# A change to a kernel

A Trainium2 kernel in raw Bass. Each change is traced through the code before it is run; then its result is given, and at the end why.

## The inputs

From the reference program:

~~~python
kernel_name = 'mk_decoder_preln_d1_seqx_r8_d90bc3'
~~~

The reference program's inputs, by name, type and shape:

~~~text
x: float32 [64, 64, 128]
ctx_1024: float32 [64, 64, 128]
L0_attn_W_DQ: float32 [128, 32]
L0_attn_b_DQ: float32 [32]
L0_attn_W_UQ: float32 [32, 1024]
L0_attn_b_UQ: float32 [1024]
L0_attn_W_DKV: float32 [128, 32]
L0_attn_b_DKV: float32 [32]
L0_attn_W_UK: float32 [32, 1024]
L0_attn_b_UK: float32 [1024]
L0_attn_W_UV: float32 [32, 1024]
L0_attn_b_UV: float32 [1024]
L0_attn_W_QR: float32 [32, 256]
L0_attn_b_QR: float32 [256]
L0_attn_W_KR: float32 [128, 32]
L0_attn_b_KR: float32 [32]
L0_attn_W_O: float32 [1024, 128]
L0_attn_b_O: float32 [128]
L0_xattn_Wg: float32 [128, 8]
L0_xattn_bg: float32 [8]
L0_xattn_W1: float32 [8, 128, 512]
L0_xattn_b1: float32 [8, 512]
L0_xattn_W2: float32 [8, 512, 128]
L0_xattn_b2: float32 [8, 128]
L0_ffn_gate_w: float32 [32, 128]
L0_ffn_gate_bias: float32 [32]
L0_ffn_w_gate: float32 [32, 64, 128]
L0_ffn_w_up: float32 [32, 64, 128]
L0_ffn_w_down: float32 [32, 128, 64]
L0_ffn_sh_gate: float32 [128, 128]
L0_ffn_sh_up: float32 [128, 128]
L0_ffn_sh_down: float32 [128, 128]
~~~

## The kernel

This version passes the check below. Parts that the changes do not touch are left out, as marked.

~~~python
import math
from contextlib import ExitStack
import concourse.bass as bass
from concourse import mybir
F32 = mybir.dt.float32
F32R = mybir.dt.float32r
ALU = mybir.AluOpType
ACT = mybir.ActivationFunctionType
AX = mybir.AxisListType
ds = bass.ds
P = 128
T, D = 4096, 128
NT = T // P
ST = 512
NS = T // ST
TPS = ST // P
S = 64
SPT = P // S
H, DK, DC, DR = 8, 128, 32, 32
QR = DC + 1
KV = DC + DR
KS = 3 * DC + 2
KLOW = slice(2 * DC, KS - 1)
E1, F1 = 8, 512
FB = F1 // P
# ... lines 26 to 29 left out
GR, GE, TOPG = 8, 4, 4
NG = NC2 // 4 * 3 + 1
NP = 4
DEPTH = 6
RAWS = 4
SCALE2 = 2.5
EPS = 1e-5
SM_SCALE = 1.0 / math.sqrt(DK + DR)
HUGE = 1e30
LAG = (4, 3)
HLAG = (1, 1)
NB = (4, 6)
RB = 3
GATE_BANKS = ((0, 1, 4, 5), (0, 1))
SLOTS = (dict(accS=4, tp=6, x2=7, trstd=10, txn=13, txT_ps=15, txT=16, lg=17, sc=19,
# ... lines 45 to 47 left out
def since(p, buffers, chunks):
    if p >= buffers:
        return buffers
    before = max(q for q in range(chunks) if q % buffers == p % buffers)
    return p + chunks - before
class Chain:
    def __init__(self, eng, sem, per=0):
        self.eng, self.sem, self.per, self.base, self.k = eng, sem, per, 0, 0
    def round(self, j):
        self.base, self.k = j * self.per, 0
    def done(self, ins):
        self.k += 1
        ins.then_inc(self.sem, 1)
        self.eng.wait_ge(self.sem, self.base + self.k)
    def end(self):
        assert self.k == self.per, (self.k, self.per)
def decoder_kernel(nc, x, ctx_in, W_DQ, b_DQ, W_UQ, b_UQ, W_DKV, b_DKV, W_UK, b_UK, W_UV, b_UV, W_QR, b_QR,
                   W_KR, b_KR, W_O, b_O, Wg, bg, W1, b1, W2, b2, gate_w, gate_bias, w_gate, w_up, w_down,
                   sh_gate, sh_up, sh_down, out):
    def tiles(ap):
        return ap.rearrange("b s d -> (b s) d").rearrange("(t p) d -> p t d", p=P)
    def row(ap):
        return ap.rearrange("(o n) -> o n", o=1)
    def col(ap):
        return ap.rearrange("(n o) -> n o", o=1)
    x_v, out_v, ctx_v = tiles(x), tiles(out), tiles(ctx_in)
    with ExitStack() as stack:
        def allocator(st):
            return lambda name, shape, dt=F32: st.enter_context(nc.sbuf_tensor(name, shape, dt))
        sb = allocator(stack)
        bank = [stack.enter_context(nc.psum_tensor(f"bank{i}", [P, 512], F32)) for i in range(8)]
# ... lines 79 to 89 left out
        before = sb("before", [P, GR, GR])
# ... lines 91 to 99 left out
        with ExitStack() as outer:
            sb = allocator(outer)
            GA = sb("GA", [P, H, KS], F32R)
            GB = sb("GB", [KV + 2, H, KS], F32R)
# ... lines 104 to 108 left out
            bkv = sb("bkv", [2 * KV, 1])
            cqz = sb("cqz", [KS, 2, TPS, SPT, P], F32R)
            kvB = sb("kvB", [KV + 2, 2, ST], F32R)
            vh, vl = (sb(n, [P, 2, TPS * SPT, 2, 2, DC], F32R) for n in ("vh", "vl"))
            lgt, pick, pick2 = (sb(n, [P, NT, E1]) for n in ("lgt", "pick", "pick2"))
            best, key, wsum = (sb(n, [P, NT, 1]) for n in ("best", "key", "wsum"))
# ... lines 115 to 141 left out
            with ExitStack() as st:
# ... lines 143 to 146 left out
                kvS = a("kvS", [2 * KV, 2, ST], F32R)
                ckvD = a("ckvD", [DC, TPS * SPT, 2, S])
                kF = a("kF", [KS, 2, ST])
                kst = a("kst", [KS, 2, H, P], F32R)
                smax = a("smax", [P, NP, H, 1])
                sm = a("sm", [P, NP, H * S])
                rden = a("rden", [P, NP, H, 1])
                ph, pl = (a(n, [P, H * S], F32R) for n in ("ph", "pl"))
# ... lines 155 to 176 left out
        def hidden(k, part, p):
            b = p % NB[k]
            if k == 0:
                return hidden1[part][:, b, :]
            return (W2h, W2l)[part][:, b * FB:(b + 1) * FB, :].rearrange("p b d -> p (b d)")
        def gate_bank(k, p):
            return bank[GATE_BANKS[k][p % len(GATE_BANKS[k])]]
        def sem(name):
            return stack.enter_context(nc.semaphore(name))
# ... lines 186 to 201 left out
        A = {n: sem("at_" + n) for n in (
            "xn xb xnT_ps xnh xnl cq_ps cqh cq kv_ps kvh kv v_ps vh v k_ps kh kl kvB s_ps sm exp p pT_ps ph pl "
            "u_ps uh ul o_ps x1 mvs max sum rden").split()}
        F = [{n: sem(f"f{k}_{n}") for n in (
            "up gate bc act m1 t hh hl dn acc accS tp x2 pstat prstd pxn pxT_ps fxh fxl chl c_ps cT chain tchain "
            "tstat trstd txn txT_ps txT lg sc").split()} for k in (1, 2)]
        s_out = sem("out_done")
        N_SMALL = 16 * (4 + 3 + 1 + 2 + 3 + 4 + 2 + 6)
        NCH = (NC1, NC2)
        def f2_dst(g):
            if g < NG - 1:
                hi, lo = ((Gh, Gl), (Uh, Ul), (Dh, Dl))[g // 4]
                c = g % 4 * 4
                return [(hi[:, c:c + 4, :], lo[:, c:c + 4, :], slice(0, 4))]
            return [(hi[:, NP2:NC2, :], lo[:, NP2:NC2, :], slice(n, n + 1))
                    for n, (hi, lo) in enumerate(((Gh, Gl), (Uh, Ul), (Dh, Dl)))]
        def f2_bank(g):
            return bank[6 + g % 2][:, :].rearrange("p (a b) -> p a b", a=4)
        def apart(dve):
            dve.memset(spare[:, :], 0.0)
        def supertile(n, s):
            return (n - s) // TPS + s // TPS if isinstance(n, int) else pair_of[0] * 2 + s // TPS
        pair_of = [None]
        def tokens(ap, b):
            return ap.rearrange("p (k b s) -> p k b s", b=SPT, s=S)[:, :, b, :]
        def attention(eng, slot, head_stage, slot_rest, after=None, at_end=None, reads_head=False,
                      early_head=False):
            tiles = 2 * TPS
            mr_parity = lambda s: (1 + (s - 1) // TPS) % 2
            def body(j, first=False, last=False):
                pair_of[0] = j
                for s in range(tiles):
                    n = j * tiles + s
                    live = lambda n, back: not (first and s < back)
                    ahead = not (last and s >= TPS)
                    m = 2 * j + 1 + s // TPS
                    if reads_head:
# ... lines 239 to 241 left out
                        if has and early:
                            head_stage(mr, mr_parity(s), stage)
                        slot(n, s, live, None)
                        if has and not early:
                            head_stage(mr, mr_parity(s), stage)
                        slot_rest(n, s, live, None)
                    else:
                        m = m if ahead else None
                        slot(n, s, live, m)
                        if ahead and s % TPS < TPS - 1:
                            head_stage(m, (1 + s // TPS) % 2, s % TPS)
                        slot_rest(n, s, live, m if s % TPS == TPS - 1 else None)
                        if ahead and s % TPS == TPS - 1:
                            head_stage(m, (1 + s // TPS) % 2, s % TPS)
# ... lines 256 to 270 left out
            def load_ctx(i):
                sp.dma_start(cst[:, i % 2, :, :], ctx_v[:, i * TPS:(i + 1) * TPS, :]).then_inc(s_ctx[i % 2], 16)
            def load_raw(g):
                w, e = (w_gate, w_up, w_down)[g // 4], slice(g % 4 * 8, g % 4 * 8 + 8)
                if g < 8:
                    dst, src = raw[:, g % RAWS, :, :], w[e].rearrange("e i h -> (e i) h").rearrange(
                        "(j p) h -> p j h", p=P)
                else:
                    dst = raw[:, g % RAWS, :, :].rearrange("p b h -> p (b h)").rearrange("p (e i) -> p e i", e=8)
                    src = w[e].rearrange("e h i -> h e i")
                sp.dma_start(dst, src).then_inc(s_raw[g % RAWS], 16)
# ... lines 282 to 318 left out
        def _(pool):
            ch = Chain(pool, s_pchain)
            def split(high, low, src):
                ch.done(pool.tensor_scalar(high, src, 1.0, 0.0, ALU.mult, ALU.add))
                return pool.tensor_tensor(low, src, high.bitcast(F32), ALU.subtract)
# ... lines 324 to 358 left out
            def split_w(n):
                pool.wait_ge(s_stage[n % 2], 16 * (n // 2 + 1))
                wh, wl = (W1h, W1l) if n < E1 else (W2h, W2l)
                c = n % E1 * FB
                split(wh[:, c:c + FB, :].rearrange("p b d -> p (b d)"), wl[:, c:c + FB, :].rearrange("p b d -> p (b d)"),
                      stage[:, n % 2, :]).then_inc(s_split, 1)
            pool.wait_ge(s_obias, 1)
            def add_obias(m):
                pool.wait_ge(A["xn"], m + 1)
                xs = x_all[:, ds(m * TPS, TPS), :]
                pool.tensor_tensor(xs, xs, obias[:, :].unsqueeze(1).to_broadcast([P, TPS, D]), ALU.add)\
                    .then_inc(A["xb"], 1)
                pool.wait_ge(A["xb"], m + 1)
            def low_keys(n, s, half):
                pool.wait_ge(A["kh"], 2 * n + half + 1)
                at = kst[KLOW, s % 2, 4 * half:4 * half + 4, :].rearrange("p h t -> p (h t)")
                pool.tensor_tensor(at, kF[KLOW, half, :], at.bitcast(F32), ALU.subtract).then_inc(A["kl"], 1)
                pool.wait_ge(A["kl"], 2 * n + half + 1)
            def copy_kv(m, q):
                pool.wait_ge(A["kvh"], m + 1)
                kv = kvS[0:KV, q, :].bitcast(F32)
                pool.tensor_tensor(kvB[0:KV, q, :], kv, one[0:KV, :].to_broadcast([KV, ST]), ALU.mult).then_inc(A["kvB"], 1)
                pool.wait_ge(A["kvB"], m + 1)
# ... lines 382 to 394 left out
            def normalise_p(n, s):
                pool.wait_ge(A["rden"], n + 1)
                at = sm[:, s % NP, :].rearrange("p (h t) -> p h t", h=H)
                pool.tensor_tensor(at, at, rden[:, s % NP, :, :].to_broadcast([P, H, S]), ALU.mult)\
                    .then_inc(A["p"], 1)
                pool.wait_ge(A["p"], n + 1)
# ... lines 401 to 406 left out
            def rstd(f, stat, name, mv, j):
                pool.wait_ge(f[stat], j + 1)
                pool.tensor_tensor(mv[:, :, 1], mv[:, :, 1], meps[:, :], ALU.add).then_inc(f[name], 1)
                pool.wait_ge(f[name], 2 * j + 1)
                pool.tensor_tensor(mv[:, :, 1], mv[:, :, 1], mhalf[:, 0:TPS], ALU.pow).then_inc(f[name], 1)
# ... lines 412 to 416 left out
                def body(i, first=False, last=False):
                    for p in range(chunks):
                        if k == 0 and first and p % FB == 0:
                            split_w(E1 + p // FB)
                        if k == 0 and not first and p == slots["trstd"]:
                            rstd(f, "tstat", "trstd", mvt, i - 1)
                        if not last and p == slots["prstd"]:
                            rstd(f, "pstat", "prstd", mvp, i + 1)
                        pool.wait_ge(f["hh"], i * chunks + p + 1)
                        pool.tensor_tensor(hidden(k, 1, p), t_s[:, p % RB, :], hidden(k, 0, p).bitcast(F32),
                                           ALU.subtract).then_inc(f["hl"], 1)
# ... lines 428 to 435 left out
        def _(act):
            def copy(dst, src):
                return act.activation(dst, src, ACT.Copy)
            for dst, b in ((wq_a, b_UQ), (wk_a, b_UK), (wv_a, b_UV)):
                act.dma_start(dst[DC:QR, :, :], b.rearrange("(o h k) -> o h k", o=1, h=H)).then_inc(s_small, 16)
            wkv_v = wkv_f[:, :].rearrange("p (r k) -> p r k", r=2)
            small = [(wdq_f[:, :].rearrange("p (r c) -> p r c", r=3), W_DQ.unsqueeze(1).to_broadcast([P, 3, DC])),
                     (wkv_v[:, :, 0:DC], W_DKV.unsqueeze(1).to_broadcast([P, 2, DC])),
                     (wkv_v[:, :, DC:KV], W_KR.unsqueeze(1).to_broadcast([P, 2, DR]))]
            small += [(bq[r * DC:(r + 1) * DC, :], col(b_DQ)) for r in range(3)]
            small += [(bkv[r * KV:r * KV + DC, :], col(b_DKV)) for r in range(2)]
            small += [(bkv[r * KV + DC:(r + 1) * KV, :], col(b_KR)) for r in range(2)]
            small += [(wqr_a[0:DC, :, DC:2 * DC], W_QR.rearrange("c (h r) -> c h r", h=H)),
                      (wqr_a[DC:QR, :, DC:2 * DC], b_QR.rearrange("(o h r) -> o h r", o=1, h=H)),
                      (wg_a[:, :], Wg), (bo_row[:, :], row(b_O)),
                      (brow[:, :], row(bg)), (gbrow[:, :], row(gate_bias)),
                      (b1f[:, :], b1.rearrange("e (b p) -> (e b) p", p=P)), (gwf[:, :], gate_w)]
            for dst, src in small:
                act.dma_start(dst, src).then_inc(s_small, 16)
            act.wait_ge(s_zero, 1)
            for half in range(2):
                act.dma_start(b2f[half * E2:half * E2 + 2 * E1:2, :], b2).then_inc(s_b2in, 16)
            act.wait_ge(s_rows, 1)
            copy(gbias[:, :], bank[7][:, 64:64 + E2])
            copy(bgb[:, :], bank[7][:, 128:128 + E1])
            copy(b1T[:, :], bank[6][:, 0:NC1])
            copy(gwT[:, :], bank[6][:, 128:128 + E2]).then_inc(s_rowsS, 1)
            heads = [bank[3 + n][:, 0:H * QR].rearrange("p (h c) -> p h c", h=H) for n in range(3)]
            act.wait_ge(s_hps, 1)
            copy(hq[:, :, 0:3 * DC].rearrange("p h (r c) -> p h r c", r=3),
                 heads[0][:, :, 0:DC].unsqueeze(2).to_broadcast([P, H, 3, DC]))
            copy(hq[:, :, 3 * DC:KS], heads[0][:, :, DC:QR].to_broadcast([P, H, 2])).then_inc(s_hT, 1)
            act.wait_ge(s_hps, 2)
            copy(hk[:, :, :], heads[1]).then_inc(s_hT, 1)
            act.wait_ge(s_hps, 3)
            act.wait_ge(s_consts, 8)
            for j in range(2):
                for r in range(2):
                    copy(hv[:, j:H:2, r, j, :], heads[2][:, j:H:2, 0:DC])
            copy(hvb[:, :, :], heads[2][:, :, DC:QR]).then_inc(s_hT, 1)
            act.wait_ge(s_gps, 1)
            for half in range(2):
                gp = bank[3 + half][0:QR, 0:4 * KS].rearrange("p (h c) -> p h c", h=4)
                hs = slice(4 * half, 4 * half + 4)
                copy(gt[0:DC, hs, :], gp[0:DC, :, :])
                copy(kbh[DC:QR, hs, :], gp[DC:QR, :, :])
            qr = bank[5][DC:2 * DC, 0:H * QR].rearrange("p (h c) -> p h c", h=H)
            copy(gt[DC:2 * DC, :, 0:3 * DC].rearrange("p h (r c) -> p h r c", r=3),
                 qr[:, :, 0:DC].unsqueeze(2).to_broadcast([DC, H, 3, DC]))
            copy(gt[DC:2 * DC, :, 3 * DC:KS], qr[:, :, DC:QR].to_broadcast([DC, H, 2])).then_inc(s_gt, 1)
            act.wait_ge(s_gps, 2)
            copy(Novh[:, :, :], bank[7][:, :].rearrange("p (k d) -> p k d", k=H // 2)).then_inc(s_G, 1)
            for i in range(NS):
                act.wait_ge(s_ctp, i + 1)
                copy(cxT[i % 2], bank[i % 2][:, :]).then_inc(s_cxT, 1)
            act.wait_ge(s_ops, 1)
            copy(obias[:, :], bank[6][:, 384:384 + D]).then_inc(s_obias, 1)
            def head_stage(m, q, stage):
                if stage == 0:
                    act.wait_ge(A["xnT_ps"], m + 1)
                    copy(xnh[:, :], bank[1][:, :]).then_inc(A["xnh"], 1)
                if stage == 1:
                    act.wait_ge(A["cq_ps"], m + 1)
                    for b in range(SPT):
                        ins = act.activation(cqz[0:3 * DC, q, :, b, b * S:(b + 1) * S],
                                             tokens(bank[1][0:3 * DC, :], b), ACT.Identity, bias=bq[:, :])
                    ins.then_inc(A["cqh"], 1)
                if stage == 2:
                    act.wait_ge(A["kv_ps"], m + 1)
                    act.activation(kvS[:, q, :], bank[1][:, :], ACT.Identity, bias=bkv[:, :])
                    act.activation(ckvD[:, :, :, :], bank[1][0:DC, :].rearrange("p (b s) -> p b s", s=S).unsqueeze(2)
                                   .to_broadcast([DC, TPS * SPT, 2, S]), ACT.Identity, bias=bkv[0:DC, :])\
                        .then_inc(A["kvh"], 1)
                if stage == 3:
                    act.wait_ge(A["v_ps"], m + 1)
                    vp = bank[1][:, 0:TPS * SPT * DC].rearrange("p (b c) -> p b c", c=DC)
                    for j in range(2):
                        at = slice(j * S, (j + 1) * S)
                        ins = copy(vh[at, q, :, :, j, :], vp[at, :, :].unsqueeze(2).to_broadcast(
                            [S, TPS * SPT, 2, DC]))
                    ins.then_inc(A["vh"], 1)
            def slot(n, s, live, m):
                if live(n, 5):
                    act.wait_ge(A["u_ps"], n - 5 + 1)
                    copy(uS[:, :, :], bank[7][:, :].rearrange("p (k t) -> p k t", t=P)).then_inc(A["uh"], 1)
                if live(n, 2):
                    act.wait_ge(A["sm"], n - 2 + 1)
                    at = sm[:, (s - 2) % NP, :]
                    act.activation(at, at, ACT.Exp, scale=SM_SCALE).then_inc(A["exp"], 1)
            def slot_rest(n, s, live, m):
                if live(n, 4):
                    act.wait_ge(A["pT_ps"], n - 4 + 1)
                    copy(ph[:, :], bank[6][:, :]).then_inc(A["ph"], 1)
                if live(n, 0):
                    for half in range(2):
                        act.wait_ge(A["k_ps"], 2 * n + half + 1)
                        copy(kst[:, s % 2, 4 * half:4 * half + 4, :].rearrange("p h t -> p (h t)"),
                             bank[2 + half][0:KS, :])
                        if live(n, 1):
                            act.wait_ge(A["kl"], 2 * (n - 1) + half + 1)
                        copy(kF[KLOW, half, :], bank[2 + half][KLOW, :]).then_inc(A["kh"], 1)
            for stage_ in range(4):
                head_stage(0, 0, stage_)
            def router1_exp(k):
                if k == 3:
                    act.wait_ge(s_shift, 1)
                    act.activation(lgt[:, :, :], lgt[:, :, :], ACT.Exp).then_inc(s_exp1, 1)
            attention(act, slot, head_stage, slot_rest, at_end=router1_exp, reads_head=True, early_head=True)
            for k in range(2):
                f, slots, chunks = F[k], SLOTS[k], NCH[k]
                def prep_x(j):
                    act.wait_ge(f["pxT_ps"], j + 1)
                    copy(fxh[:, ds((j % 2) * ST, ST)], bank[7][:, :]).then_inc(f["fxh"], 1)
                def prep_c(j):
                    act.wait_ge(f["c_ps"], j + 1)
                    copy(cT[:, ds((j % 2) * ST, ST)], bank[7][0:2 * E2, :]).then_inc(f["cT"], 1)
                def acc_out(j):
                    if k == 0:
                        act.wait_ge(f["acc"], j + 1)
                    else:
                        act.wait_ge(f["dn"], (j + 1) * chunks)
                    copy(accS[:, :], bank[6][:, :]).then_inc(f["accS"], 1)
                def tail_x(j):
                    act.wait_ge(f["txT_ps"], j + 1)
                    copy(xTt[:, :], bank[7][:, :]).then_inc(f["txT"], 1)
                def tail_sc(j):
                    act.wait_ge(f["lg"], j + 1)
                    act.activation(scores[:, ds(j * TPS, TPS), :],
                                   bank[7][:, 0:TPS * E2].rearrange("p (t e) -> p t e", t=TPS),
                                   ACT.Sigmoid).then_inc(f["sc"], 1)
                def high(n, p, wrapped):
                    act.wait_ge(f["t"], n + 1)
                    if p >= NB[k] or wrapped:
                        act.wait_ge(f["dn"], n - since(p, NB[k], chunks) + 1)
                    copy(hidden(k, 0, p), t_s[:, p % RB, :]).then_inc(f["hh"], 1)
                def body(i, first=False, last=False):
                    for p in range(chunks):
                        n = i * chunks + p
                        if not first and p == slots["accS"]:
                            acc_out(i - 1)
                        if k == 0 and not first and p == slots["txT"]:
                            tail_x(i - 1)
                        if k == 0 and not first and p == slots["sc"]:
                            tail_sc(i - 1)
                        if not last and p == slots["pxT"]:
                            prep_x(i + 1)
                        if not last and p == slots["cT"]:
                            prep_c(i + 1)
                        act.wait_ge(f["gate"], n + 1)
                        if not first or p >= RB:
# ... lines 586 to 609 left out
        def _(dve):
            tt, ts = dve.tensor_tensor, dve.tensor_scalar
            ch = Chain(dve, s_dchain)
            ch.done(dve.memset(cqz[:, :, :, :, :].bitcast(F32), 0.0))
            for b in range(SPT):
                for q in range(2):
                    dve.memset(cqz[3 * DC:KS, q, :, b, b * S:(b + 1) * S].bitcast(F32), 1.0)
            dve.memset(kvB[KV:KV + 2, :, :].bitcast(F32), 1.0)
            for g in range(NG):
# ... lines 619 to 630 left out
            ch.done(ins)
            for t in range(NT):
                ins = dve.bn_aggr(mv1[:, t, :], st6[:, t, :])
            ins.then_inc(s_stat, 1)
            dve.wait_ge(s_gt, 1)
            for half in range(2):
                hs = slice(4 * half, 4 * half + 4)
                ins = tt(kbl[DC:QR, hs, :], bank[3 + half][DC:QR, 0:4 * KS].rearrange("p (h c) -> p h c", h=4),
                         kbh[DC:QR, hs, :].bitcast(F32), ALU.subtract)
            ins.then_inc(s_kb, 1)
            dve.wait_ge(s_small, N_SMALL)
            dve.wait_ge(s_G, 1)
            tt(bo_row[:, :], bank[6][0:1, 256:256 + D], bo_row[:, :], ALU.add).then_inc(s_orow, 1)
            tt(Novl[:, :, :], bank[7][0:2 * DC, :].rearrange("p (k d) -> p k d", k=H // 2),
               Novh[0:2 * DC, :, :].bitcast(F32), ALU.subtract).then_inc(s_nlow, 1)
            dve.wait_ge(s_rowsS, 1)
            dve.wait_ge(s_lg1, NS)
            tt(lgt[:, :, :], bank[2][:, 0:NT * E1].rearrange("p (t e) -> p t e", t=NT),
               bgb[:, :].unsqueeze(1).to_broadcast([P, NT, E1]), ALU.add).then_inc(s_lgt, 1)
            def router1_best():
                dve.wait_ge(s_lgt, 1)
                dve.wait_ge(s_consts, 8)
                rev_b = rev[:, :].unsqueeze(1).to_broadcast([P, NT, E1])
                def first_of(dst, values, top, k):
                    ch.done(dve.tensor_reduce(top[:, :, :], values, AX.X, ALU.max))
                    ch.done(tt(dst[:, :, :], values, top[:, :, :].to_broadcast([P, NT, E1]), ALU.is_equal))
                    ch.done(tt(dst[:, :, :], dst[:, :, :], rev_b, ALU.mult))
                    ch.done(dve.tensor_reduce(k[:, :, :], dst[:, :, :], AX.X, ALU.max))
                    ch.done(tt(dst[:, :, :], dst[:, :, :], k[:, :, :].to_broadcast([P, NT, E1]), ALU.is_equal))
                first_of(pick, lgt[:, :, :], best, key)
                ch.done(dve.scalar_tensor_tensor(pick2[:, :, :], pick[:, :, :], -HUGE, lgt[:, :, :], ALU.mult,
                                                 ALU.add))
                first_of(pick2, pick2[:, :, :], wsum, key)
                tt(lgt[:, :, :], lgt[:, :, :], best[:, :, :].to_broadcast([P, NT, E1]), ALU.subtract)\
                    .then_inc(s_shift, 1)
                ch.done(tt(pick[:, :, :], pick[:, :, :], pick2[:, :, :], ALU.add))
            def router1_weights():
                dve.wait_ge(s_exp1, 1)
                ch.done(tt(pick[:, :, :], lgt[:, :, :], pick[:, :, :], ALU.mult))
                ch.done(dve.tensor_reduce(wsum[:, :, :], pick[:, :, :], AX.X, ALU.add))
                ch.done(dve.reciprocal(wsum[:, :, :], wsum[:, :, :]))
                ch.done(tt(pick[:, :, :], pick[:, :, :], wsum[:, :, :].to_broadcast([P, NT, E1]), ALU.mult))
                dve.tensor_copy(c1[:, :, :].rearrange("p t (e q) -> p (t e) q", q=2),
                                pick[:, :, :].rearrange("p t e -> p (t e)").unsqueeze(2)
                                .to_broadcast([P, NT * E1, 2])).then_inc(s_c1, 1)
            dve.wait_ge(s_rstd1, 1)
            dve.wait_ge(s_kbrow, 32)
            dve.wait_ge(s_gsplit, 2)
            stt = dve.scalar_tensor_tensor
            def normalise1(m):
                dve.tensor_copy(mvs[:, :, :], mv1[:, ds(m * TPS, TPS), :]).then_inc(A["mvs"], 1)
                dve.wait_ge(A["mvs"], m + 1)
                for t in range(TPS):
                    ins = ts(xn[:, t, :].unsqueeze(1), x_all[:, ds(m * TPS + t, 1), :], mvs[:, t, 0:1], mvs[:, t, 1:2],
                             ALU.subtract, ALU.mult)
                ins.then_inc(A["xn"], 1)
            def head_stage(m, q, stage):
                if stage == 0:
                    dve.wait_ge(A["xnh"], m + 1)
                    tt(xnl[:, :], bank[1][:, :], xnh[:, :].bitcast(F32), ALU.subtract).then_inc(A["xnl"], 1)
                if stage == 1:
                    dve.wait_ge(A["cqh"], m + 1)
                    for b in range(SPT):
                        at = cqz[DC:2 * DC, q, :, b, b * S:(b + 1) * S]
                        ins = stt(at, tokens(bank[1][DC:2 * DC, :], b), bq[DC:2 * DC, :], at.bitcast(F32),
                                  ALU.add, ALU.subtract)
                    ins.then_inc(A["cq"], 1)
                if stage == 2:
                    dve.wait_ge(A["kvh"], m + 1)
                    at = kvS[KV:2 * KV, q, :]
                    stt(at, bank[1][KV:2 * KV, :], bkv[KV:2 * KV, :], at.bitcast(F32), ALU.add, ALU.subtract)\
                        .then_inc(A["kv"], 1)
                if stage == 3:
                    dve.wait_ge(A["vh"], m + 1)
                    vp = bank[1][:, 0:TPS * SPT * DC].rearrange("p (b c) -> p b c", c=DC)
                    for j in range(2):
                        at = slice(j * S, (j + 1) * S)
                        ins = tt(vl[at, q, :, :, j, :], vp[at, :, :].unsqueeze(2).to_broadcast(
                            [S, TPS * SPT, 2, DC]), vh[at, q, :, :, j, :].bitcast(F32), ALU.subtract)
                    ins.then_inc(A["v"], 1)
            def slot(n, s, live, m):
                if live(n, 2):
                    b = (s - 2) % NP
                    dve.wait_ge(A["s_ps"], n - 2 + 1)
                    sc = bank[4 + (s - 2) % 2][:, :].rearrange("p (h t) -> p h t", h=H)
                    dve.tensor_reduce(smax[:, b, :, :], sc, AX.X, ALU.max).then_inc(A["max"], 1)
                    dve.wait_ge(A["max"], n - 2 + 1)
                    tt(sm[:, b, :].rearrange("p (h t) -> p h t", h=H), sc, smax[:, b, :, :].to_broadcast([P, H, S]),
                       ALU.subtract).then_inc(A["sm"], 1)
                if live(n, 6):
                    if (s - 6) % TPS == 0:
                        dve.wait_ge(A["xb"], supertile(n - 6, s - 6) + 1)
                    dve.wait_ge(A["o_ps"], n - 6 + 1)
                    xs = x_all[:, ds(n - 6, 1), :]
                    tt(xs, xs, bank[0][:, 0:D].unsqueeze(1), ALU.add).then_inc(A["x1"], 1)
            def slot_rest(n, s, live, m):
                if live(n, 5):
                    dve.wait_ge(A["uh"], n - 5 + 1)
                    tt(uS[2 * DC:P, :, :], bank[7][2 * DC:P, :].rearrange("p (k t) -> p k t", t=P),
                       uS[2 * DC:P, :, :].bitcast(F32), ALU.subtract).then_inc(A["ul"], 1)
                if live(n, 2):
                    b = (s - 2) % NP
                    dve.wait_ge(A["exp"], n - 2 + 1)
                    dve.tensor_reduce(smax[:, b, :, :], sm[:, b, :].rearrange("p (h t) -> p h t", h=H), AX.X, ALU.add)\
                        .then_inc(A["sum"], 1)
                    dve.wait_ge(A["sum"], n - 2 + 1)
                    dve.reciprocal(rden[:, b, :, :], smax[:, b, :, :]).then_inc(A["rden"], 1)
                if live(n, 4):
                    dve.wait_ge(A["ph"], n - 4 + 1)
                    tt(pl[:, :], bank[6][:, :], ph[:, :].bitcast(F32), ALU.subtract).then_inc(A["pl"], 1)
            normalise1(0)
            for stage_ in range(4):
                head_stage(0, 0, stage_)
            normalise1(1)
            attention(dve, slot, head_stage, slot_rest, after=normalise1, reads_head=True,
                      at_end=lambda k: router1_best() if k == 1 else None)
            router1_weights()
            dve.wait_ge(A["x1"], NT)
            dve.wait_ge(s_c1, 1)
            ch.done(dve.memset(chl[:, :, :].bitcast(F32), 0.0))
            for k in range(2):
                f, slots, chunks = F[k], SLOTS[k], NCH[k]
                pc = Chain(dve, f["chain"], (2, 20)[k])
                tc = Chain(dve, f["tchain"], 1)
                def stats(j, st_buf, mv, chain, out_name):
                    for t in range(TPS):
                        ins = dve.bn_stats(st_buf[:, t, :], x_all[:, ds(j * TPS + t, 1), :].rearrange("p a d -> p (a d)"))
                    chain.done(ins)
                    apart(dve)
                    for t in range(TPS):
                        ins = dve.bn_aggr(mv[:, t, :], st_buf[:, t, :])
                    ins.then_inc(f[out_name], 1)
                def normalise(j, dst, mv, rstd, out_name):
                    dve.wait_ge(f[rstd], 2 * (j + 1))
                    for t in range(TPS):
                        ins = ts(dst[:, t, :].unsqueeze(1), x_all[:, ds(j * TPS + t, 1), :], mv[:, t, 0:1],
                                 mv[:, t, 1:2], ALU.subtract, ALU.mult)
                    ins.then_inc(f[out_name], 1)
                def low_x(j):
                    dve.wait_ge(f["fxh"], j + 1)
                    at = ds((j % 2) * ST, ST)
                    tt(fxl[:, at], bank[7][:, :], fxh[:, at].bitcast(F32), ALU.subtract).then_inc(f["fxl"], 1)
                def residual(j):
                    dve.wait_ge(f["tp"], j + 1)
                    xs = x_all[:, ds(j * TPS, TPS), :]
                    tt(xs, xs, bank[7][:, :].rearrange("p (t d) -> p t d", t=TPS), ALU.add).then_inc(f["x2"], 1)
                def split_c1(j):
                    cj = c1[:, ds(j * TPS, TPS), :]
                    pc.done(dve.tensor_copy(chl[:, :, 0:2 * E1], cj))
                    tt(chl[:, :, E2:E2 + 2 * E1], cj, chl[:, :, 0:2 * E1].bitcast(F32), ALU.subtract)\
                        .then_inc(f["chl"], 1)
                def route_groups(j):
                    pc.done(tt(sb_s[:, :, :], scores[:, ds(j * TPS, TPS), :],
                               gbias[:, :].unsqueeze(1).to_broadcast([P, TPS, E2]), ALU.add))
                    v = sb_s[:, :, :].rearrange("p t (g e) -> p (t g) e", e=GE)
                    tt(pairs[:, :, 0:3], v[:, :, 0:3], v[:, :, 1:4], ALU.add)
                    tt(pairs[:, :, 3:5], v[:, :, 0:2], v[:, :, 2:4], ALU.add)
                    pc.done(tt(pairs[:, :, 5:6], v[:, :, 0:1], v[:, :, 3:4], ALU.add))
                    pc.done(dve.tensor_reduce(gsc[:, :, :].rearrange("p t g -> p (t g)"), pairs[:, :, :], AX.X, ALU.max))
                def route_rank(j):
                    other = gsc[:, :, :].unsqueeze(2).to_broadcast([P, TPS, GR, GR])
                    own = gsc[:, :, :].unsqueeze(3).to_broadcast([P, TPS, GR, GR])
                    tt(cmp1[:, :, :, :], other, own, ALU.is_gt)
                    pc.done(tt(cmp2[:, :, :, :], other, own, ALU.is_equal))
                    pc.done(tt(cmp2[:, :, :, :], cmp2[:, :, :, :],
                               before[:, :, :].unsqueeze(1).to_broadcast([P, TPS, GR, GR]), ALU.mult))
                    pc.done(tt(cmp1[:, :, :, :], cmp1[:, :, :, :], cmp2[:, :, :, :], ALU.add))
                    pc.done(dve.tensor_reduce(grank[:, :, :, :], cmp1[:, :, :, :], AX.X, ALU.add))
                    pc.done(ts(grank[:, :, :, :], grank[:, :, :, :], float(TOPG), None, ALU.is_lt))
# ... lines 800 to 813 left out
                def route_weights(j):
                    pc.done(tt(rep[:, :, :], rep[:, :, :], scores[:, ds(j * TPS, TPS), :], ALU.mult))
                    pc.done(dve.tensor_reduce(csum[:, :, :], rep[:, :, :], AX.X, ALU.add))
                    pc.done(ts(csum[:, :, :], csum[:, :, :], 1e-20, None, ALU.add))
                    pc.done(dve.reciprocal(csum[:, :, :], csum[:, :, :]))
                    pc.done(ts(csum[:, :, :], csum[:, :, :], SCALE2, None, ALU.mult))
                    pc.done(tt(rep[:, :, :], rep[:, :, :], csum[:, :, :].to_broadcast([P, TPS, E2]), ALU.mult))
                    pc.done(dve.tensor_copy(chl[:, :, 0:E2], rep[:, :, :]))
                    tt(chl[:, :, E2:2 * E2], rep[:, :, :], chl[:, :, 0:E2].bitcast(F32), ALU.subtract)\
                        .then_inc(f["chl"], 1)
# ... lines 824 to 843 left out
                def tail_step(p, j):
                    if p == slots["x2"]:
                        residual(j)
                        if k == 0:
                            tc.round(j)
                            dve.wait_ge(f["x2"], j + 1)
                            apart(dve)
                            stats(j, st6t, mvt, tc, "tstat")
                    if k == 0 and p == slots["txn"]:
                        normalise(j, xnt, mvt, "trstd", "txn")
# ... lines 854 to 888 left out
        def _(pe):
            mm = pe.matmul
            def transpose(dst, src):
                n = src.shape[0]
                return pe.transpose(dst, src, ident[0:n, 0:n])
            pe.wait_ge(s_consts, 8)
            for g in range(NG):
                if g < NG - 1:
                    pe.wait_ge(s_raw[g % RAWS], 16 * (g // RAWS + 1))
                else:
                    pe.wait_ge(s_rsh, 16 * 3)
                if g >= 2:
                    pe.wait_ge(s_f2l, g - 1)
                if g < NG - 1:
                    for c in range(4):
                        ins = transpose(f2_bank(g)[:, c, :], raw[:, g % RAWS, c, :])
                else:
                    for c in range(3):
                        ins = transpose(f2_bank(g)[:, c, :], rsh[:, c, :])
                ins.then_inc(s_f2ps, 1)
            pe.wait_ge(s_small, N_SMALL)
            pe.wait_ge(s_f2l, NG)
            for at, r in ((64, gbrow), (128, brow)):
                mm(bank[7][:, at:at + r.shape[1]], ones_r[:, :], r[:, :], start=True, stop=True)
            transpose(bank[6][:, 0:NC1], b1f[:, :])
            transpose(bank[6][:, 128:128 + E2], gwf[:, :]).then_inc(s_rows, 1)
            for n, w in enumerate((wq_a, wk_a, wv_a)):
                for h in range(H):
                    ins = transpose(bank[3 + n][:, h * QR:(h + 1) * QR], w[:, h, :])
                ins.then_inc(s_hps, 1)
            pe.wait_ge(s_hT, 3)
            for h in range(H):
                mm(bank[3 + h // 4][0:QR, h % 4 * KS:(h % 4 + 1) * KS], hk[:, h, :], hq[:, h, :], start=True, stop=True)
            for h in range(H):
                ins = transpose(bank[5][0:2 * DC, h * QR:(h + 1) * QR], wqr_a[:, h, :])
            ins.then_inc(s_gps, 1)
            pe.wait_ge(s_rowsS, 1)
            for h in range(H):
                mm(bank[7][:, h // 2 * D:(h // 2 + 1) * D], hv[:, h, :, :, :].rearrange("p r j c -> p (r j c)"),
                   wo_a[:, h, :], start=(h % 2 == 0), stop=(h % 2 == 1))
            for h in range(H):
                ins = mm(bank[6][0:1, 256:256 + D], hvb[:, h, :], wo_a[:, h, :], start=(h == 0), stop=(h == H - 1))
            ins.then_inc(s_gps, 1)
            def context(i):
                pe.wait_ge(s_ctx[i % 2], 16 * (i // 2 + 1))
                if i >= 2:
                    pe.wait_ge(s_cxT, i - 1)
                for t in range(TPS):
                    ins = transpose(bank[i % 2][:, t * P:(t + 1) * P], cst[:, i % 2, t, :])
                ins.then_inc(s_ctp, 1)
            context(0)
            for i in range(NS):
                if i + 1 < NS:
                    context(i + 1)
                if i == 0:
                    pe.wait_ge(s_orow, 1)
                    mm(bank[6][:, 384:384 + D], ones_r[:, :], bo_row[:, :], start=True, stop=True).then_inc(s_ops, 1)
                pe.wait_ge(s_cxT, i + 1)
                for t in range(TPS):
                    at = (i * TPS + t) * E1
                    ins = mm(bank[2][:, at:at + E1], cxT[i % 2][:, t * P:(t + 1) * P], wg_a[:, :],
                             start=True, stop=True)
                ins.then_inc(s_lg1, 1)
            pe.wait_ge(s_obias, 1)
            pe.wait_ge(s_nlow, 1)
            pe.wait_ge(s_lgt, 1)
            pe.wait_ge(s_gsplit, 2)
            pe.wait_ge(s_kbrow, 32)
            def three(dst, wh, wl, xh, xl, start=True, stop=True):
                mm(dst, wh, xh, start=start, stop=False)
                mm(dst, wh, xl, start=False, stop=False)
                return mm(dst, wl, xh, start=False, stop=stop)
            def head_stage(m, q, stage):
                if stage == 0:
                    pe.wait_ge(A["xn"], m + 1)
                    if not (isinstance(m, int) and m == 0):
                        pe.wait_ge(A["v"], m)
                    for t in range(TPS):
                        ins = transpose(bank[1][:, t * P:(t + 1) * P], xn[:, t, :])
                    ins.then_inc(A["xnT_ps"], 1)
                if stage == 1:
                    pe.wait_ge(A["xnl"], m + 1)
                    three(bank[1][0:3 * DC, :], wdqh[:, :], wdql[:, :], xnh[:, :], xnl[:, :]).then_inc(A["cq_ps"], 1)
                if stage == 2:
                    pe.wait_ge(A["cq"], m + 1)
                    three(bank[1][:, :], wkvh[:, :], wkvl[:, :], xnh[:, :], xnl[:, :]).then_inc(A["kv_ps"], 1)
                if stage == 3:
                    for b in range(TPS * SPT):
                        ins = transpose(bank[1][:, b * DC:(b + 1) * DC], ckvD[:, b, :, :].rearrange("p j s -> p (j s)"))
                    ins.then_inc(A["v_ps"], 1)
            def slot(n, s, live, m):
                if live(n, 6):
                    pe.wait_ge(A["ul"], n - 6 + 1)
                    if live(n, 7):
                        pe.wait_ge(A["x1"], n - 6)
                    for c in range(H // 2):
                        mm(bank[0][:, 0:D], uS[:, c, :], Novh[:, c, :], start=(c == 0), stop=False)
                        ins = mm(bank[0][:, 0:D], uS[0:2 * DC, c, :], Novl[:, c, :], start=False, stop=(c == H // 2 - 1))
                    ins.then_inc(A["o_ps"], 1)
                if live(n, 5):
                    if (s - 5) % TPS == 0:
                        pe.wait_ge(A["v"], supertile(n - 5, s - 5) + 1)
                    pe.wait_ge(A["pl"], n - 5 + 1)
                    q = (s - 5) // TPS % 2
                    for b in range(SPT):
                        v, w = (z[:, q, (s - 5) % TPS * SPT + b, :, :, :].rearrange("p r j c -> p (r j c)")
                                for z in (vh, vl))
                        ins = three(tokens(bank[7][:, :], b), v, w, tokens(ph[:, :], b), tokens(pl[:, :], b))
                    ins.then_inc(A["u_ps"], 1)
                if live(n, 4):
                    pe.wait_ge(A["p"], n - 4 + 1)
                    for c in range(H // 2):
                        ins = transpose(bank[6][:, c * P:(c + 1) * P], sm[:, (s - 4) % NP, c * P:(c + 1) * P])
                    ins.then_inc(A["pT_ps"], 1)
                if live(n, 0):
                    q, at = s // TPS % 2, slice(s % TPS * P, (s % TPS + 1) * P)
                    if s % TPS == 0:
                        pe.wait_ge(A["kv"], supertile(n, s) + 1)
                        pe.wait_ge(A["kvB"], supertile(n, s) + 1)
                    for half in range(2):
                        if live(n, 1):
                            pe.wait_ge(A["kh"], 2 * (n - 1) + half + 1)
                        for h in range(4 * half, 4 * half + 4):
                            dst = bank[2 + half][0:KS, h % 4 * P:(h % 4 + 1) * P]
                            mm(dst, GA[:, h, :], kvS[:, q, at], start=True, stop=False)
                            ins = mm(dst, GB[:, h, :], kvB[:, q, at], start=False, stop=True)
                        ins.then_inc(A["k_ps"], 1)
            def slot_rest(n, s, live, m):
                if live(n, 1):
                    if m is not None:
                        pe.wait_ge(A["kv"], m + 1)
                    t, q = (s - 1) % TPS, (s - 1) // TPS % 2
                    if t == 0:
                        pe.wait_ge(A["cq"], supertile(n - 1, s - 1) + 1)
                    pe.wait_ge(A["kl"], 2 * n)
                    for b in range(SPT):
                        ins = mm(bank[4 + (s - 1) % 2][:, :].rearrange("p (h t) -> p h t", h=H), cqz[:, q, t, b, :],
                                 kst[:, (s - 1) % 2, :, b * S:(b + 1) * S], start=(b == 0), stop=(b == SPT - 1))
                    ins.then_inc(A["s_ps"], 1)
            for stage_ in range(4):
                if stage_ == 3:
                    pe.wait_ge(A["kv"], 1)
                head_stage(0, 0, stage_)
            attention(pe, slot, head_stage, slot_rest)
            for k in range(2):
                f, slots, chunks, lag = F[k], SLOTS[k], NCH[k], LAG[k]
                def up_product(i, p, first):
                    n = i * chunks + p
                    at = ds((i % 2) * ST, ST)
                    xh, xl = fxh[:, at], fxl[:, at]
                    if p == 0:
                        pe.wait_ge(f["fxl"], i + 1)
                        pe.wait_ge(f["cT"], i + 1)
                    banks = len(GATE_BANKS[k])
                    if not first or p >= banks:
                        pe.wait_ge(f["act"], n - since(p, banks, chunks) + 1)
                    wrapped = not first or p >= 2
                    if k == 0 and p % FB == 0 and (not first or p >= 2 * FB):
                        pe.wait_ge(f["t"], n - FB)
                    gh, gl = (W1h, W1l) if k == 0 else (Gh, Gl)
                    three(gate_bank(k, p)[:, :], gh[:, p, :], gl[:, p, :], xh, xl).then_inc(f["gate"], 1)
                    if wrapped and k == 1:
                        pe.wait_ge(f["t"], n - since(p, 2, chunks) + 1)
                    if k == 1:
                        three(bank[4 + p % 2][:, :], Uh[:, p, :], Ul[:, p, :], xh, xl).then_inc(f["up"], 1)
                        if p < NP2:
                            mm(bank[2 + p % 2][:, :], sel[:, p, :], cT[:, at], start=True, stop=True)\
                                .then_inc(f["bc"], 1)
                    elif p % FB == 0:
                        mm(bank[2 + p // FB % 2][:, :], sel[:, p // FB, :], cT[:, at], start=True, stop=True)\
                            .then_inc(f["bc"], 1)
                def down_product(j, p, first):
                    n = j * chunks + p
                    if k == 0 and first and p % FB == 0:
                        pe.wait_ge(s_split, E1 + p // FB + 1)
                    pe.wait_ge(f["hl"], n + 1)
                    if p == 0 and not first:
                        pe.wait_ge(f["accS"], j)
                    wh, wl = (W2h, W2l) if k == 0 else (Dh, Dl)
                    last = p == chunks - 1
                    ins = three(bank[6][:, :], wh[:, p, :], wl[:, p, :], hidden(k, 0, p), hidden(k, 1, p),
                                start=(p == 0), stop=(last and k == 1))
                    ins.then_inc(f["dn"], 1)
                    if last and k == 0:
                        c = cT[:, ds((j % 2) * ST, ST)]
                        mm(bank[6][:, :], b2h[:, :], c, start=False, stop=False)
                        mm(bank[6][:, :], b2l[:, :], c, start=False, stop=True).then_inc(f["acc"], 1)
                def to_tokens(j):
                    pe.wait_ge(f["accS"], j + 1)
                    for t in range(TPS):
                        ins = transpose(bank[7][:, t * P:(t + 1) * P], accS[:, t * P:(t + 1) * P])
                    ins.then_inc(f["tp"], 1)
                def tail_x(j):
                    pe.wait_ge(f["txn"], j + 1)
                    for t in range(TPS):
                        ins = transpose(bank[7][:, t * P:(t + 1) * P], xnt[:, t, :])
                    ins.then_inc(f["txT_ps"], 1)
                def tail_logits(j):
                    pe.wait_ge(f["txT"], j + 1)
                    for t in range(TPS):
                        ins = mm(bank[7][:, t * E2:(t + 1) * E2], xTt[:, t * P:(t + 1) * P], gwT[:, :],
                                 start=True, stop=True)
                    ins.then_inc(f["lg"], 1)
                def prep_x(j, after_tail):
                    pe.wait_ge(f["pxn"], j + 1)
                    if k == 0 and after_tail:
                        pe.wait_ge(f["sc"], j - 1)
                    for t in range(TPS):
                        ins = transpose(bank[7][:, t * P:(t + 1) * P], xnp[:, t, :])
                    ins.then_inc(f["pxT_ps"], 1)
                def wait_prep_c(j):
                    pe.wait_ge(f["fxl"], j + 1)
                    pe.wait_ge(f["chl"], j + 1)
                def prep_c(j):
                    for t in range(TPS):
                        ins = transpose(bank[7][0:2 * E2, t * P:(t + 1) * P], chl[:, t, :].bitcast(F32))
                    ins.then_inc(f["c_ps"], 1)
# ... lines 1106 to 1124 left out
                if k == 1:
                    pe.wait_ge(F[0]["sc"], NS)
                else:
                    pe.wait_ge(s_split, E1)
# ... lines 1129 to 1142 left out
_INS = ["x", "ctx_1024", "L0_attn_W_DQ", "L0_attn_b_DQ", "L0_attn_W_UQ", "L0_attn_b_UQ", "L0_attn_W_DKV",
# ... lines 1144 to 1147 left out
def kernel(**inputs):
# ... lines 1149 to 1153 left out
    for name in _INS:
        a = _np.ascontiguousarray(inputs[name])
        arrays[f"in_{name}"] = a
        args.append(nc.dram_tensor(f"in_{name}", a.shape, mybir.dt.from_np(a.dtype), kind="ExternalInput").ap())
    args.append(nc.dram_tensor("out_0", (64, 64, 128), F32, kind="ExternalOutput").ap())
# ... lines 1159 to 1162 left out
~~~

## The check

Each version is built for the chip and then run in the instruction-level simulator with its race detector on. The run must end, and the outputs must be finite and agree with the reference within bounds. A version can fail by a data race, a semaphore race, a deadlock, NaN or inf, wrong values, a read of memory that it has not written, or a refusal by the build. The simulator fills memory that was never written with NaN and refuses most reads of bytes that still belong to an earlier tile.

## Change 1, to the kernel above

~~~diff
--- before.py
+++ after.py
@@ -508,7 +508,7 @@
                         .then_inc(A["kvh"], 1)
                 if stage == 3:
                     act.wait_ge(A["v_ps"], m + 1)
-                    vp = bank[1][:, 0:TPS * SPT * DC].rearrange("p (b c) -> p b c", c=DC)
+                    vp = bank[0][:, D:D + TPS * SPT * DC].rearrange("p (b c) -> p b c", c=DC)
                     for j in range(2):
                         at = slice(j * S, (j + 1) * S)
                         ins = copy(vh[at, q, :, :, j, :], vp[at, :, :].unsqueeze(2).to_broadcast(
@@ -702,7 +702,7 @@
                         .then_inc(A["kv"], 1)
                 if stage == 3:
                     dve.wait_ge(A["vh"], m + 1)
-                    vp = bank[1][:, 0:TPS * SPT * DC].rearrange("p (b c) -> p b c", c=DC)
+                    vp = bank[0][:, D:D + TPS * SPT * DC].rearrange("p (b c) -> p b c", c=DC)
                     for j in range(2):
                         at = slice(j * S, (j + 1) * S)
                         ins = tt(vl[at, q, :, :, j, :], vp[at, :, :].unsqueeze(2).to_broadcast(
@@ -961,8 +961,6 @@
             def head_stage(m, q, stage):
                 if stage == 0:
                     pe.wait_ge(A["xn"], m + 1)
-                    if not (isinstance(m, int) and m == 0):
-                        pe.wait_ge(A["v"], m)
                     for t in range(TPS):
                         ins = transpose(bank[1][:, t * P:(t + 1) * P], xn[:, t, :])
                     ins.then_inc(A["xnT_ps"], 1)
@@ -974,7 +972,7 @@
                     three(bank[1][:, :], wkvh[:, :], wkvl[:, :], xnh[:, :], xnl[:, :]).then_inc(A["kv_ps"], 1)
                 if stage == 3:
                     for b in range(TPS * SPT):
-                        ins = transpose(bank[1][:, b * DC:(b + 1) * DC], ckvD[:, b, :, :].rearrange("p j s -> p (j s)"))
+                        ins = transpose(bank[0][:, D + b * DC:D + (b + 1) * DC], ckvD[:, b, :, :].rearrange("p j s -> p (j s)"))
                     ins.then_inc(A["v_ps"], 1)
             def slot(n, s, live, m):
                 if live(n, 6):
~~~

### Trace

1. The hunks.
- ACT stage 3: `vp` moves from `bank[1][:, 0:256]` to `bank[0][:, D:D + 256]`, columns 128..383.
- DVE stage 3: the same move.
- PE stage 0: `pe.wait_ge(A["v"], m)` is removed for m > 0.
- PE stage 3: the eight transposes write `bank[0]` from 128 in steps of 32.

2. Size and legality. TPS*SPT*DC = 4*2*32 = 256; 128+256 = 384 fp32, within the 512 of a bank. All three names use the same columns. ACT and DVE may read PSUM, and DVE's second input `vh` is in SBUF. The o product owns columns 0..127, so no data bytes overlap.

3. Does the removed wait expose bank 1? Stage 0 of m+1 follows slot 4m's `slot_rest`. The last bank 1 readers for m are now ACT's `kvS` and `ckvD` activations, then DVE's `stt` that increments `kv`. In slot 4m-1, PE's `slot_rest` executes `pe.wait_ge(A["kv"], m + 1)`, and DVE had waited on `kvh` before that. Bank 1 is free. In the prologue `pe.wait_ge(A["kv"], 1)` does the same.

4. Did the wait protect something else? From slot 6 on, PE at slot n still waits for `ul` n-5, which DVE gives in slot n-1 after its reads of score tile n-3; this covers the score bank reused in slot n. `xnh` and `xnl` are rewritten only after new `xnT_ps`, later in PE order than the old products. `ckvD` is rewritten after a new `kv_ps`, later than the stage 3 transposes. Nothing else hangs on it.

5. Can the v transposes write bank 0 while DVE adds x1 from it? Take m=2: PE stage 3 is in slot 7, after o of tile 1. DVE's x1 for tile 1 is in its `slot(7)`. The dispatch in `attention` is partly left out, but `mr_parity` uses s-1, so readers run a stage one slot behind PE: stage 2 in slot 7. DVE has no `early_head`, so that stage follows `slot(7)`. Its `kv` = 3 therefore comes after x1 in the strict FIFO, and PE waits for it before transposing. Closed.

6. Can PE's o of slot 8 write bank 0 during ACT's vh copy? The o product waits only for `ul` 3 and `x1` 2. ACT stage 3 runs in slot 8, either before or after ACT's `slot`; the definition of `early` is unseen. The old code constrains it: u of tile 3 (supertile 0, parity 0) also runs in PE slot 8 and reads `vh[:, 0]`, while m=2 rewrites parity 0. Only `act.wait_ge(A["u_ps"], n - 5 + 1)` in ACT's slot 8 can guard that, so stage 3 must come after it for the passing version to be free of a race. PE issues o before u, and matmuls complete in order, so `u_ps` = 4 implies o of slot 8 has finished. DVE's vl waits for `vh` and inherits this.

7. And o of slot 9? It waits for `ul` = 4, given by DVE in `slot_rest(8)`, after DVE's stage 3 in slot 8, which had waited for `vh`. Both v readers are done. A middle trip, m=4 (slots 15, 16, 17), has the same distances. For m=1, slots 4 and 5 have no o. On the final pair no head stage runs once `ahead` is false.

8. Flags. The o start at c=0 clears bits over all of bank 0, with v data waiting in 128..383. The Trainium skill's PSUM page says bits are cleared, not data, and v never accumulates. No transpose comes inside an o group, since both run whole in PE order. The bits are harmless.

9. Do DVE's x1 read and ACT's vh read meet in slot 8? x1 waits for `o_ps`, vh for `u_ps` and `v_ps`; no printed line orders them. The Trainium skill's PSUM page counts two engines reading one bank and quadrant as a collision, at disjoint columns too. Here both are reads, nothing is overwritten, and whether the detector flags two reads is not settled. This stays open.

10. Deadlock: only a wait was removed. Before the FFN reuses banks 0 and 1, DVE waits `x1` for NT.

11. Weighing. Every pair with a write is ordered by `o_ps`, `v_ps`, `kv`, `u_ps` or `ul`. The riskiest new access is the vh copy beside o in bank 0, closed by ACT's `u_ps` wait if stage 3 is not early. The unordered read pair of step 9 is the main way to fail, as a bank conflict. A pass is forecast.

Verdict before the run: it passes the check (chance of passing: 64 in 100).

### Result

The version failed with a data race.

~~~text
PsumBankConflict: PSUM bank conflict (core 0): Activation READ(bank0) and the earlier DVE READ(bank0) both use PSUM bank 0, partitions 0-31, and nothing orders them: the earlier instruction is DVE instruction #177 and engine Activation is only synchronized with DVE instructions through #176.
Prior Instruction I-3034 : DVE TensorTensor out=[dt.float32@x_all_set:R[DVE_tmp_3041][[4096, 128], [1, 128]]] in=[dt.float32@x_all_set:R[DVE_tmp_3041][[4096, 128], [1, 128]], dt.float32@bank0_set:[[512, 128], [1, 128]]] op=AluOpType.add  update:S[at_x1]++1
Current Instruction I-1308 : ACT Activation wait:S[at_v_ps]>=R[Activation_tmp_1305] out=[dt.float32r@vh_set:[[2048, 64], [64, 16], [1, 32]]] in=[dt.float32@bank0_set+128:[[512, 64], [32, 8], [0, 2], [1, 32]], 0, 1, 0] func=ActivationFunctionType.Copy 
~~~

## Trying a fix

Step 9 found this: I-3034 is DVE's x1 addition reading bank 0, and I-1308 is ACT's `vh` copy, which waits only for `v_ps`. A repair can make ACT wait for the same slot's x1; its tile is 4m-6, so the count is 4m-5, from m=2 on.

~~~diff
--- before.py
+++ after.py
@@ -509,4 +509,6 @@
                 if stage == 3:
                     act.wait_ge(A["v_ps"], m + 1)
+                    if not (isinstance(m, int) and m < 2):
+                        act.wait_ge(A["x1"], m * TPS - 5)
                     vp = bank[0][:, D:D + TPS * SPT * DC].rearrange("p (b c) -> p b c", c=DC)
                     for j in range(2):
~~~

For m=2 ACT waits for x1 = 3, so DVE's read and the o product before it are finished. DVE's next x1 follows its own wait for `vh`, closing the other side. That x1 needs only ACT work of earlier slots, so no cycle of waits appears. The risk is the slot number, which likely follows from the left-out dispatch, and another bank 0 pair that the first message hid. Chance of passing: 86 in 100.

The patched version passed the check.

The run confirms that the added `x1` wait orders the reported reads and that no deadlock or other fault shows; the patched version was not run on a chip. It cures the fault and keeps the change whole, giving up only the freedom of ACT's copy to start before that addition. That "its tile is 4m-6" rests on left-out dispatch lines, as the try's risk sentence allows; the passing run agrees with it.

## Why change 1 failed

The deciding rule, in the Trainium skill's PSUM page, goes by bank and partitions, reads against reads included, so disjoint columns do not help. In the starting kernel v lay in bank 1, so in the attention loop only DVE read bank 0.

A chip could be harmed if the two reads overlap in time: the page measured ScalarE-read with VectorE-read on one bank and quadrant as `PSUM_COLLISION`, mostly with wrong data.

The trace in hindsight. Step 9 found the pair: "no printed line orders them". It cited the rule that disjoint columns still collide, then set it aside with "Here both are reads, nothing is overwritten" and left open whether the detector flags reads. The PSUM page it cited says reads against reads are included. Step 11 named this pair "the main way to fail" and still forecast a pass, resting on "Every pair with a write", so a lack of order already found was ranked below a pass.

Step 3 also misplaces a stage. For PE, `head_stage` with `s % TPS < TPS - 1` runs before `slot_rest`, so stage 0 of m+1 follows `slot`, not "slot 4m's `slot_rest`". The step still closes, because the `kv` wait it uses is in slot 4m-1. In step 7, "no head stage runs once `ahead` is false" holds for PE only. With the readers one slot behind, their stage 3 of m=7 falls in slot 28, where `ahead` is already false in the last body; the lines that dispatch it are left out, but the distances there are the same, so the ordering in step 7 still holds. The trace named no second fault, and the patched version showed none.

To carry over. When a change puts a second tensor into unused columns of a PSUM bank, list every PE, ACT and DVE access to that bank, reads included, and find the wait or chain of waits that orders each cross-engine pair sharing a quadrant.
